# A change to a kernel

A Trainium2 kernel in Tile for eight cores. Each change is traced through the code before it is run; then its result is given, and at the end why.

## The inputs

From the reference program:

~~~python
kernel_name = 'mk_macaron_d1_jaxref_r8_b718cc'
~~~

The reference program's inputs, by name, type and shape, before any split over the cores:

~~~text
L0_attn_x: bfloat16 [8, 256, 128]
L0_attn_W_q: bfloat16 [128, 128]
L0_attn_W_k: bfloat16 [128, 128]
L0_attn_W_v: bfloat16 [128, 128]
L0_attn_W_o: bfloat16 [128, 128]
L0_ffn_gate_w: bfloat16 [8, 128]
L0_ffn_shared_gate: bfloat16 [256, 128]
L0_ffn_shared_up: bfloat16 [256, 128]
L0_ffn_shared_down: bfloat16 [128, 256]
L0_ffn_r_gate: bfloat16 [8, 256, 128]
L0_ffn_r_up: bfloat16 [8, 256, 128]
L0_ffn_r_down: bfloat16 [8, 128, 256]
~~~

## The kernel

This version passes the check below. Lines that stand in the diff are not repeated here, as marked.

~~~python
import math
import numpy as np
from concourse import mybir
A = mybir.AluOpType
F = mybir.ActivationFunctionType
X = mybir.AxisListType.X
BF = mybir.dt.bfloat16
F16 = mybir.dt.float16
F32 = mybir.dt.float32
U32 = mybir.dt.uint32
# ... lines 11 to 18 stand in the diff
    import ml_dtypes
    d = np.arange(H) % 8
    freq = np.exp(-math.log(10000.0) * (2.0 * (d // 2)) / 8.0)
    col = np.arange(256)
    pos = 2 * (col % 128) + col // 128
    ang = freq[:, None] * pos[None, :]
    c = np.cos(ang)
# ... lines 26 to 37 stand in the diff
    pass
def kernel(tc, ins, outs):
    nc = tc.nc
    V, S, P, T = nc.vector, nc.scalar, nc.gpsimd, nc.tensor
    out = outs[0]
    bf_np, f32_np = _tables()
    id_d = nc.inline_tensor(bf_np[0], name="mk_const_id")
    cb_d = nc.inline_tensor(bf_np[1], name="mk_const_cs")
    cf_d = nc.inline_tensor(f32_np, name="mk_const_f32")
    with tc.sbuf_pool(name="w", bufs=1) as wp:
        k = Ctx()
# ... lines 49 to 55 stand in the diff
        sgn = wt("sgn", [128, 2, 128])
        sun = wt("sun", [128, 2, 128])
        sdn = wt("sdn", [128, 256])
        wn = wt("wn", [128, 4, 128])
        sgT = wt("sgT", [128, 1, 256])
        suT = wt("suT", [128, 1, 256])
        sdT = wt("sdT", [128, 2, 128])
        rgT = wt("rgT", [128, 1, 2048])
        ruT = wt("ruT", [128, 1, 2048])
        rdT = wt("rdT", [128, 2, 1024])
        wT = wt("wT", [128, 4, 128])
        xin = ins["L0_attn_x"][:, :, :].rearrange("b t h -> (b t) h")
        nc.sync.dma_start(out=k.x[:], in_=xin.rearrange("(p j) h -> p j h", j=2))
        def tr(t, ap):
            nc.sync.dma_start_transpose(out=t[:], in_=ap)
        tr(ruT, ins["L0_ffn_r_up"][:, :, :].rearrange("e f h -> (e f) h"))
        tr(rgT, ins["L0_ffn_r_gate"][:, :, :].rearrange("e f h -> (e f) h"))
# ... lines 73 to 338 stand in the diff
            )
            cc.wait_inc(recv, 16, acquire=[every[:]])
        nc.sync.dma_start(out=out[:, :, :].rearrange("r (p j) h -> p r (j h)", j=2), in_=every[:])
~~~

## The check

Each version is built for the chip and then run in the instruction-level simulator with its race detector on. The run must end, and the outputs must be finite and agree with the reference within bounds. A version can fail by a data race, a semaphore race, a deadlock, NaN or inf, wrong values, a read of memory that it has not written, or a refusal by the build. The simulator fills memory that was never written with NaN and refuses most reads of bytes that still belong to an earlier tile. Tile gives a tile its slot at its first write; tiles of one tag take their slots in the order in which the code first writes them, while other ready work may be reordered; a deadlock over slots is found when the kernel is built.

## Change 1, to the kernel above

~~~diff
--- before.py
+++ after.py
@@ -11,8 +11,9 @@
 H = 128
 NE = 8
 EPS = 1e-5
-SHIFT = 8.0
-QCLAMP = 100.0
+SAFE = (70.0 * 8.0**0.5) ** 2
+GROUPS = [list(range(8))]
+ET = mybir.EngineType
 def input_shard_spec():
     return {"L0_attn_x": (("core_a", "core_b", "hbm"), None, None)}
 def _tables():
@@ -26,12 +27,16 @@
     s = np.sin(ang) * np.where(d % 2 == 0, -1.0, 1.0)[:, None]
     sc = 8.0**-0.25
     cs = np.stack([c * sc, c * sc, s * sc, s * sc], axis=1).reshape(H, 4 * 256)
+    i = np.arange(H)
     ident = np.eye(H)
-    bf = (ident.astype(ml_dtypes.bfloat16), cs.astype(ml_dtypes.bfloat16))
+    swap = np.eye(H)[i ^ 1]
+    block = (i[:, None] // 8 == i[None, :] // 8).astype(np.float64)
+    idt = np.concatenate([ident, swap, block], axis=1)
+    bf = (idt.astype(ml_dtypes.bfloat16), cs.astype(ml_dtypes.bfloat16))
     jm = np.zeros((H, 4))
     for j in range(4):
         jm[:, j] = (np.arange(H) % 32) // 8 == j
-    f32 = np.concatenate([np.arange(H)[:, None], np.full((H, 1), -SHIFT), jm, np.zeros((H, 2))], axis=1)
+    f32 = np.concatenate([np.arange(H)[:, None], np.zeros((H, 1)), jm, np.zeros((H, 2))], axis=1)
     f32[:, 6:8] = -0.5
     return bf, f32.astype(np.float32)
 class Ctx:
@@ -49,7 +54,7 @@
         def wt(name, shape, dt=BF):
             return wp.tile(shape, dt, name=name)
         k.x = wt("x", [128, 2, H])
-        idt = wt("idt", [128, 128])
+        idt = wt("idt", [128, 384])
         cb = wt("cb", [128, 1024])
         cf = wt("cf", [128, 8], F32)
         gw = wt("gw", [8, H])
@@ -73,266 +78,418 @@
         tr(rdT, ins["L0_ffn_r_down"][:, :, :].rearrange("e h f -> (e h) f"))
         nc.scalar.dma_start(out=idt[:], in_=id_d[:, :])
         nc.scalar.dma_start(out=gw[:], in_=ins["L0_ffn_gate_w"][:, :])
+        P.dma_start(out=cf[:], in_=cf_d[:, :])
         nc.scalar.dma_start(out=sgn[:], in_=ins["L0_ffn_shared_gate"][:, :].rearrange("(f p) h -> p f h", p=128))
         nc.scalar.dma_start(out=sun[:], in_=ins["L0_ffn_shared_up"][:, :].rearrange("(f p) h -> p f h", p=128))
-        P.dma_start(out=cf[:], in_=cf_d[:, :])
-        P.dma_start(out=sdn[:], in_=ins["L0_ffn_shared_down"][:, :])
+        nc.scalar.dma_start(out=sdn[:], in_=ins["L0_ffn_shared_down"][:, :])
         for i, w in enumerate("qkvo"):
-            P.dma_start(out=wn[:, i], in_=ins["L0_attn_W_" + w][:, :])
-        P.dma_start(out=cb[:], in_=cb_d[:, :])
-        ident = idt[:]
+            nc.sync.dma_start(out=wn[:, i], in_=ins["L0_attn_W_" + w][:, :])
+        nc.sync.dma_start(out=cb[:], in_=cb_d[:, :])
+        ident = idt[:, 0:128]
+        swap = idt[:, 128:256]
+        block = idt[:, 256:384]
         ctab = cb[:, 0:512].rearrange("p (a t) -> p a t", a=2)
         stab = cb[:, 512:1024].rearrange("p (a t) -> p a t", a=2)
         iotap = cf[:, 0:1]
         jmask = cf[:, 2:6]
-        shift = cf[:, 1:2]
         mhalf = cf[:, 6:8]
-        wqT, wkT, wvT, woT = (wT[:, i : i + 1] for i in range(4))
-        iota = wt("iota", [128, 1024], F16)
-        P.iota(iota[:], pattern=[[1, 1024]], base=0, channel_multiplier=0, allow_small_or_imprecise_dtypes=True)
+        wqT, wkT, wvT, woT = (wT[:, i] for i in range(4))
+        junk = wt("junk", [128, 512])
+        V.memset(junk[:], 0.0)
         ones = wt("ones", [128, 128])
         V.memset(ones[:], 1.0)
         vaug = wt("vaug", [128, 2, 16, 9])
         V.memset(vaug[:], 1.0)
+        iota = wt("iota", [128, 1024], F16)
+        P.iota(iota[:], pattern=[[1, 1024]], base=0, channel_multiplier=0, allow_small_or_imprecise_dtypes=True)
         gwT = wt("gwT", [128, 8])
         nsg = wt("nsg", [128, 8], F32)
+        gwc = wt("gwc", [8, 128], F32)
+        gws = wt("gws", [8, 1], F32)
+        gwn = wt("gwn", [8, 2, 128])
+        gwT2 = wt("gwT2", [128, 2, 8])
+        wog = wt("wog", [128, 2, 8])
         wsw = wt("wsw", [128, 2, 128])
-        def prep_weights(pp):
-            p1 = pp.tile([128, 4, 128], BF, name="pw1", tag="xe", bufs=2)
-            for f in range(2):
-                T.transpose(p1[:, f], sgn[:, f], ident)
-                T.transpose(p1[:, 2 + f], sun[:, f], ident)
-            S.copy(sgT[:, 0], p1[:, 0:2].rearrange("p a b -> p (a b)"))
-            S.copy(suT[:, 0], p1[:, 2:4].rearrange("p a b -> p (a b)"))
-            p2 = pp.tile([128, 6, 128], BF, name="pw2", tag="xe", bufs=2)
+        m8b = wt("m8b", [128, 2, 8], F32)
+        ixb_ = wt("ixb_", [128, 2, 8], U32)
+        def warm(dst, n):
+            for _ in range(n):
+                T.matmul(dst, lhsT=ident, rhs=junk[:], start=True, stop=True, skip_group_check=True)
+        def stats(sp, xt, n):
+            st = sp.tile([128, 2, 6], F32, name=f"st{n}")
+            mv = sp.tile([128, 2, 2], F32, name=f"mv{n}")
+            rs = sp.tile([128, 2], F32, name=f"rs{n}")
+            nmr = sp.tile([128, 2], F32, name=f"nmr{n}")
+            ve = sp.tile([128, 2], F32, name=f"ve{n}")
+            for j in range(2):
+                V.bn_stats(st[:, j], xt[:, j])
+            for j in range(2):
+                V.bn_aggr(mv[:, j], st[:, j])
+            V.tensor_scalar(ve[:], mv[:, :, 1], EPS, None, A.add)
+            P.tensor_tensor(rs[:], ve[:], mhalf, A.pow)
+            return mv, rs, nmr
+        def normed(sp, xt, mv, rs, nmr, n):
+            y = sp.tile([128, 2, H], BF, name=f"y{n}")
+            V.scalar_tensor_tensor(nmr[:], mv[:, :, 0], -1.0, rs[:], A.mult, A.mult)
+            for j in range(2):
+                S.activation(y[:, j], xt[:, j], F.Identity, bias=nmr[:, j : j + 1], scale=rs[:, j : j + 1])
+            return y
+        def pick(lg, m8, ix):
+            for j in range(2):
+                V.max(m8[:, j], lg[:, j])
+            for j in range(2):
+                V.max_index(ix[:, j], m8[:, j], lg[:, j])
+        def ffn(xt, n, out_dt):
+            first = n == 1
+            with tc.sbuf_pool(name=f"f{n}", bufs=1) as sp, tc.psum_pool(name=f"fp{n}", bufs=1, reuse_waits="tile") as pp:
+                def ps(name, tag, shape, dt=F32):
+                    bufs = {"misc": 1, "xe": 2, "gu": 4, "acc": 1}[tag]
+                    return pp.tile(shape, dt, name=f"{name}{n}", tag=tag, bufs=bufs)
+                def sb(name, shape, dt=BF):
+                    return sp.tile(shape, dt, name=f"{name}{n}")
+                acc = ps("acc", "acc", [128, 2, 256])
+                accf = acc[:].rearrange("p j t -> p (j t)")
+                if first:
+                    m8, ix = sb("m8", [128, 2, 8], F32), sb("ix", [128, 2, 8], U32)
+                    warm(accf, 5)
+                    px = ps("px", "xe", [128, 2, 128], BF)
+                    xT = sb("xT", [128, 2, 128])
+                    for j in range(2):
+                        T.transpose(px[:, j], xt[:, j], ident)
+                    S.copy(xT[:], px[:])
+                    pg = ps("pg", "misc", [128, 8], BF)
+                    T.transpose(pg[:], gw[:], ident[0:8, 0:8])
+                else:
+                    m8, ix = m8b, ixb_
+                mv, rs, nmr = stats(sp, xt, n)
+                if first:
+                    V.tensor_copy(gwT[:], pg[:])
+                    lg = ps("lg", "gu", [128, 3, 8])
+                    for j in range(2):
+                        T.matmul(lg[:, j], lhsT=xT[:, j], rhs=gwT[:], start=True, stop=True)
+                    T.matmul(lg[:, 2], lhsT=ones[:], rhs=gwT[:], start=True, stop=True)
+                    L = sb("L", [128, 2, 8], F32)
+                    V.tensor_scalar(nsg[:], lg[:, 2], -1.0, None, A.mult)
+                    for j in range(2):
+                        V.scalar_tensor_tensor(L[:, j], nsg[:], mv[:, j, 0:1], lg[:, j], A.mult, A.add)
+                    pick(L, m8, ix)
+                key = sb("key", [128, 2], F32)
+                idf = sb("idf", [128, 2], F32)
+                z = sb("z", [128, 2], F32)
+                th = sb("th", [128, 2], F32)
+                rss = sb("rss", [128, 2], F32)
+                D = sb("D", [128, 2, 1024])
+                V.tensor_scalar(key[:], ix[:, :, 0], 128.0, iotap, A.mult, A.add)
+                def onehot(q, j):
+                    c = slice(q * 512, q * 512 + 512)
+                    V.tensor_scalar(D[:, j, c], iota[:, c], key[:, j : j + 1], None, A.is_equal)
+                onehot(0, 0)
+                onehot(0, 1)
+                V.tensor_tensor(z[:], m8[:, :, 0], rs[:], A.mult)
+                S.activation(th[:], z[:], F.Tanh, scale=0.5)
+                y = normed(sp, xt, mv, rs, nmr, n)
+                onehot(1, 0)
+                onehot(1, 1)
+                V.scalar_tensor_tensor(rss[:], th[:], 1.0, rs[:], A.add, A.mult)
+                ys = sb("ys", [128, 2, H])
+                for j in range(2):
+                    V.tensor_scalar(ys[:, j], xt[:, j], mv[:, j, 0:1], rss[:, j : j + 1], A.subtract, A.mult)
+                if first:
+                    p1 = ps("p1", "gu", [128, 4, 128], BF)
+                    for f in range(2):
+                        T.transpose(p1[:, f], sgn[:, f], ident)
+                        T.transpose(p1[:, 2 + f], sun[:, f], ident)
+                    S.copy(sgT[:, 0], p1[:, 0:2].rearrange("p a b -> p (a b)"))
+                    S.copy(suT[:, 0], p1[:, 2:4].rearrange("p a b -> p (a b)"))
+                warm(accf, 4)
+                pT = ps("pT", "misc", [128, 2, 128], BF)
+                yT = sb("yT", [128, 2, 128])
+                for j in range(2):
+                    T.transpose(pT[:, j], y[:, j], ident)
+                S.copy(yT[:], pT[:])
+                yTf = yT[:].rearrange("p j t -> p (j t)")
+                xe = sb("xe", [128, NE, 2, 128])
+                def gather(q):
+                    for j in range(2):
+                        pe = ps("pe", "xe", [128, 4, 128])
+                        T.matmul(pe[:], lhsT=ys[:, j], rhs=D[:, j, q * 512 : q * 512 + 512], start=True, stop=True)
+                        dst = xe[:, q * 4 : q * 4 + 4, j]
+                        if j == 0:
+                            S.activation(dst, pe[:], F.Copy, scale=0.5)
+                        else:
+                            V.tensor_scalar(dst, pe[:], 0.5, None, A.mult)
+                gather(0)
+                gather(1)
+                V.tensor_copy(idf[:], ix[:, :, 0])
+                dg = sb("dg", [128, 2, 128])
+                for j in range(2):
+                    V.tensor_scalar(dg[:, j], ident, idf[:, j : j + 1], None, A.mult)
+                gs = ps("gs", "gu", [128, 2, 256])
+                us = ps("us", "gu", [128, 2, 256])
+                for f in range(2):
+                    T.matmul(gs[:, f], lhsT=sgT[:, 0, f * 128 : f * 128 + 128], rhs=yTf, start=True, stop=True)
+                for f in range(2):
+                    T.matmul(us[:, f], lhsT=suT[:, 0, f * 128 : f * 128 + 128], rhs=yTf, start=True, stop=True)
+                ss = sb("ss", [128, 2, 256])
+                us_ = sb("us_", [128, 2, 256])
+                hs = sb("hs", [128, 2, 256])
+                S.activation(ss[:], gs[:], F.Silu)
+                S.copy(us_[:], us[:])
+                P.tensor_tensor(hs[:], ss[:], us_[:], A.mult)
+                def expand(w, f):
+                    t = ps("r", "gu", [128, 256])
+                    for e in range(NE):
+                        c = e * 256 + f * 128
+                        T.matmul(
+                            t[:], lhsT=w[:, 0, c : c + 128], rhs=xe[:, e].rearrange("p j t -> p (j t)"),
+                            start=(e == 0), stop=(e == NE - 1),
+                        )
+                    return t
+                ixs = sb("ixs", [128, 256])
+                M = sb("M", [128, NE, 256])
+                h = sb("h", [128, 2, 256])
+                sg = sb("sg", [128, 2, 256])
+                hm = sb("hm", [128, NE, 2, 256])
+                def down(w, lh, last=False):
+                    for j in range(2):
+                        T.matmul(
+                            acc[:, j, 0:128], lhsT=lh[:, j * 128 : j * 128 + 128], rhs=w,
+                            start=down.first, stop=last, skip_group_check=True,
+                        )
+                        down.first = False
+                down.first = True
+                order = [0, 1, 6, 2, 3, 4, 7, 5]
+                pool_e = (6, 7)
+                for f in range(2):
+                    g = expand(rgT, f)
+                    S.activation(sg[:, f], g[:], F.Silu)
+                    if f == 0:
+                        ixb = ps("ixb", "misc", [128, 2, 128])
+                        for j in range(2):
+                            T.matmul(ixb[:, j], lhsT=ones[:], rhs=dg[:, j], start=True, stop=True)
+                        V.tensor_copy(ixs[:], ixb[:].rearrange("p j t -> p (j t)"))
+                        for e in range(NE):
+                            V.tensor_scalar(M[:, e], ixs[:], float(e), None, A.is_equal)
+                    u = expand(ruT, f)
+                    if f == 1:
+                        if first:
+                            prep_late(ps)
+                        for e in range(NE):
+                            down(rdT[:, 0, e * 128 : e * 128 + 128], hm[:, e, 0])
+                    V.tensor_tensor(h[:, f], sg[:, f], u[:], A.mult)
+                    for e in order:
+                        eng = P if e in pool_e else V
+                        eng.tensor_tensor(hm[:, e, f], h[:, f], M[:, e], A.mult)
+                    if f == 0:
+                        for fs in range(2):
+                            down(sdT[:, fs], hs[:, fs])
+                for e in order:
+                    down(rdT[:, 1, e * 128 : e * 128 + 128], hm[:, e, 1], e == order[-1])
+                if first:
+                    finish_late()
+                xo = wt(f"xo{n}", [128, 2, H], out_dt)
+                for j in range(2):
+                    V.scalar_tensor_tensor(xo[:, j], acc[:, j, 0:128], 0.5, xt[:, j], A.mult, A.add)
+            return xo
+        late = {}
+        def prep_sd(ps):
+            pass
+        def prep_late(ps):
+            p2 = ps("p2", "xe", [128, 6, 128], BF)
+            p3 = ps("p3", "xe", [128, 2, 128])
             for f in range(2):
                 T.transpose(p2[:, f], sdn[:, f * 128 : f * 128 + 128], ident)
             for i in range(4):
                 T.transpose(p2[:, 2 + i], wn[:, i], ident)
+            for i in range(2):
+                T.matmul(p3[:, i], lhsT=wn[:, i], rhs=swap, start=True, stop=True)
             S.copy(sdT[:], p2[:, 0:2])
-            S.copy(wT[:], p2[:, 2:6])
-        def prep_swap():
+            late.update(p2=p2, p3=p3)
+        def finish_late():
+            S.copy(wT[:], late["p2"][:, 2:6])
+            S.copy(wsw[:], late["p3"][:])
+        def gate_late(pp):
+            V.tensor_reduce(gws[:], gw[:], X, A.add)
+            V.tensor_scalar(gws[:], gws[:], 1.0 / H, None, A.mult)
+            V.tensor_scalar(gwc[:], gw[:], gws[:], None, A.subtract)
+            V.tensor_copy(gwn[:, 0], gwc[:])
+            V.tensor_tensor(gwn[:, 1], gwc[:], gwn[:, 0], A.subtract)
+            pg = pp.tile([128, 2, 8], BF, name="pg2", tag="m", bufs=2)
             for i in range(2):
-                src = wT[:, i].rearrange("p (m two) -> p m two", two=2)
-                dst = wsw[:, i].rearrange("p (m two) -> p m two", two=2)
-                for b in range(2):
-                    P.tensor_copy(dst[:, :, b], src[:, :, 1 - b])
-        def layernorm(sp, xt, n):
-            st = sp.tile([128, 2, 6], F32, name=f"st{n}")
-            mv = sp.tile([128, 2, 2], F32, name=f"mv{n}")
-            ve = sp.tile([128, 2], F32, name=f"ve{n}")
-            rs = sp.tile([128, 2], F32, name=f"rs{n}")
-            y = sp.tile([128, 2, H], BF, name=f"y{n}")
-            for j in range(2):
-                V.bn_stats(st[:, j], xt[:, j])
-            for j in range(2):
-                V.bn_aggr(mv[:, j], st[:, j])
-            P.tensor_scalar(ve[:], mv[:, :, 1], EPS, None, A.add)
-            P.tensor_tensor(rs[:], ve[:], mhalf, A.pow)
-            for j in range(2):
-                V.tensor_scalar(y[:, j], xt[:, j], mv[:, j, 0:1], rs[:, j : j + 1], A.subtract, A.mult)
-            return mv, rs, y
-        def transpose2(sp, pp, y, n, tag, bufs=1):
-            ps = pp.tile([128, 2, 128], BF, name=f"psT{n}", tag=tag, bufs=bufs)
-            yT = sp.tile([128, 2, 128], BF, name=f"yT{n}")
-            for j in range(2):
-                T.transpose(ps[:, j], y[:, j], ident)
-            V.tensor_copy(yT[:], ps[:])
-            return yT
-        def ffn(xt, n, out_dt):
-            xT_raw = None
-            with tc.sbuf_pool(name=f"f{n}", bufs=1) as sp, tc.psum_pool(name=f"fp{n}", bufs=1, reuse_waits="tile") as pp:
-                def ps(name, tag, bufs, shape, dt=F32):
-                    return pp.tile(shape, dt, name=name, tag=tag, bufs=bufs)
-                if n == 1:
-                    pg = ps("pg", "misc", 2, [128, 8], BF)
-                    T.transpose(pg[:], gw[:], ident[0:8, 0:8])
-                    V.tensor_copy(gwT[:], pg[:])
-                    ps8 = ps("ps8", "misc", 2, [128, 8])
-                    T.matmul(ps8[:], lhsT=ones[:], rhs=gwT[:], start=True, stop=True)
-                    V.tensor_scalar(nsg[:], ps8[:], -1.0, None, A.mult)
-                    px = ps("px", "misc", 2, [128, 2, 128], BF)
-                    xT_raw = sp.tile([128, 2, 128], BF, name="xT")
-                    for j in range(2):
-                        T.transpose(px[:, j], xt[:, j], ident)
-                    S.copy(xT_raw[:], px[:])
-                mv, rs, y = layernorm(sp, xt, n)
-                yT = transpose2(sp, pp, y, n, "misc", 2)
-                if n == 1:
-                    prep_weights(pp)
-                lg = ps(f"lg{n}", "misc", 2, [128, 2, 8])
-                L = sp.tile([128, 2, 8], F32, name=f"L{n}")
-                m8 = sp.tile([128, 2, 8], F32, name=f"m8{n}")
-                ix = sp.tile([128, 2, 8], U32, name=f"ix{n}")
-                for j in range(2):
-                    lt = xT_raw[:, j] if xT_raw is not None else yT[:, j]
-                    T.matmul(lg[:, j], lhsT=lt, rhs=gwT[:], start=True, stop=True)
-                if xT_raw is not None:
-                    for j in range(2):
-                        V.scalar_tensor_tensor(L[:, j], nsg[:], mv[:, j, 0:1], lg[:, j], A.mult, A.add)
-                else:
-                    V.tensor_copy(L[:], lg[:])
-                for j in range(2):
-                    V.max(m8[:, j], L[:, j])
-                for j in range(2):
-                    V.max_index(ix[:, j], m8[:, j], L[:, j])
-                key = sp.tile([128, 2], F32, name=f"key{n}")
-                idf = sp.tile([128, 2], F32, name=f"idf{n}")
-                V.tensor_scalar(key[:], ix[:, :, 0], 128.0, iotap, A.mult, A.add)
-                V.tensor_copy(idf[:], ix[:, :, 0])
-                D = sp.tile([128, 2, 1024], BF, name=f"D{n}")
-                dg = sp.tile([128, 2, 128], BF, name=f"dg{n}")
-                for j in range(2):
-                    V.tensor_scalar(D[:, j], iota[:], key[:, j : j + 1], None, A.is_equal)
-                for j in range(2):
-                    V.tensor_scalar(dg[:, j], ident, idf[:, j : j + 1], None, A.mult)
-                ixb = ps(f"ixb{n}", "misc", 2, [128, 2, 128])
-                for j in range(2):
-                    T.matmul(ixb[:, j], lhsT=ones[:], rhs=dg[:, j], start=True, stop=True)
-                ixs = sp.tile([128, 256], BF, name=f"ixs{n}")
-                V.tensor_copy(ixs[:], ixb[:].rearrange("p j t -> p (j t)"))
-                M = sp.tile([128, NE, 256], BF, name=f"M{n}")
-                for e in range(NE):
-                    V.tensor_scalar(M[:, e], ixs[:], float(e), None, A.is_equal)
-                z = sp.tile([128, 2], F32, name=f"z{n}")
-                sc = sp.tile([128, 2], F32, name=f"sc{n}")
-                if xT_raw is not None:
-                    V.tensor_tensor(z[:], m8[:, :, 0], rs[:], A.mult)
-                else:
-                    V.tensor_copy(z[:], m8[:, :, 0])
-                S.activation(sc[:], z[:], F.Tanh, scale=0.5)
-                V.tensor_scalar(sc[:], sc[:], 0.5, 0.5, A.mult, A.add)
-                ys = sp.tile([128, 2, H], BF, name=f"ys{n}")
-                for j in range(2):
-                    V.tensor_scalar(ys[:, j], y[:, j], sc[:, j : j + 1], None, A.mult)
-                acc = ps(f"acc{n}", "acc", 1, [128, 2, 128])
-                gs = ps(f"gs{n}", "gu", 3, [128, 2, 256])
-                us = ps(f"us{n}", "gu", 3, [128, 2, 256])
-                yTf = yT[:].rearrange("p j t -> p (j t)")
-                for f in range(2):
-                    T.matmul(gs[:, f], lhsT=sgT[:, 0, f * 128 : f * 128 + 128], rhs=yTf, start=True, stop=True)
-                for f in range(2):
-                    T.matmul(us[:, f], lhsT=suT[:, 0, f * 128 : f * 128 + 128], rhs=yTf, start=True, stop=True)
-                ss = sp.tile([128, 2, 256], BF, name=f"ss{n}")
-                hs = sp.tile([128, 2, 256], BF, name=f"hs{n}")
-                S.activation(ss[:], gs[:], F.Silu)
-                V.tensor_tensor(hs[:], ss[:], us[:], A.mult)
-                for j in range(2):
-                    for f in range(2):
-                        T.matmul(
-                            acc[:, j], lhsT=hs[:, f, j * 128 : j * 128 + 128], rhs=sdT[:, f],
-                            start=(j == 0 and f == 0), stop=False, skip_group_check=True,
-                        )
-                xe = sp.tile([128, NE, 2, 128], BF, name=f"xe{n}")
-                for q in range(2):
-                    for j in range(2):
-                        pe = ps(f"pe{n}", "xe", 2, [128, 4, 128])
-                        T.matmul(pe[:], lhsT=ys[:, j], rhs=D[:, j, q * 512 : q * 512 + 512], start=True, stop=True)
-                        S.copy(xe[:, q * 4 : q * 4 + 4, j], pe[:])
-                u = ps(f"u{n}", "gu", 3, [128, 2, 256])
-                for e in range(NE):
-                    for f in range(2):
-                        c = e * 256 + f * 128
-                        T.matmul(
-                            u[:, f], lhsT=ruT[:, 0, c : c + 128], rhs=xe[:, e].rearrange("p j t -> p (j t)"),
-                            start=(e == 0 and f == 0), stop=(e == NE - 1), skip_group_check=True,
-                        )
-                h = sp.tile([128, 2, 256], BF, name=f"h{n}")
-                sg = sp.tile([128, 2, 256], BF, name=f"sg{n}")
-                for f in range(2):
-                    g = ps(f"g{n}", "gu", 3, [128, 256])
-                    for e in range(NE):
-                        c = e * 256 + f * 128
-                        T.matmul(
-                            g[:], lhsT=rgT[:, 0, c : c + 128], rhs=xe[:, e].rearrange("p j t -> p (j t)"),
-                            start=(e == 0), stop=(e == NE - 1),
-                        )
-                    S.activation(sg[:, f], g[:], F.Silu)
-                    V.tensor_tensor(h[:, f], sg[:, f], u[:, f], A.mult)
-                hm = sp.tile([128, NE, 2, 256], BF, name=f"hm{n}")
-                for e in range(NE):
-                    eng = P if e in (2, 5) else V
-                    eng.tensor_tensor(hm[:, e], h[:], M[:, e, None, :].broadcast_to([128, 2, 256]), A.mult)
-                order = [0, 1, 3, 4, 2, 6, 7, 5]
-                for e in order:
-                    for j in range(2):
-                        for f in range(2):
-                            T.matmul(
-                                acc[:, j], lhsT=hm[:, e, f, j * 128 : j * 128 + 128], rhs=rdT[:, f, e * 128 : e * 128 + 128],
-                                start=False, stop=(e == order[-1] and f == 1), skip_group_check=True,
-                            )
-                xo = wt(f"xo{n}", [128, 2, H], out_dt)
-                V.scalar_tensor_tensor(xo[:], acc[:], 0.5, xt[:], A.mult, A.add)
-            return xo
+                T.transpose(pg[:, i], gwn[:, i], ident[0:8, 0:8])
+            V.tensor_copy(gwT2[:], pg[:])
+            pw = pp.tile([128, 8], F32, name="pwog", tag="m", bufs=2)
+            for i in range(2):
+                T.matmul(pw[:], lhsT=wn[:, 3], rhs=gwT2[:, i], start=(i == 0), stop=(i == 1))
+            V.tensor_copy(wog[:, 0], pw[:])
+            V.tensor_tensor(wog[:, 1], pw[:], wog[:, 0], A.subtract)
         def attn(xt):
             n = 2
             with tc.sbuf_pool(name="at", bufs=1) as sp, tc.psum_pool(name="ap", bufs=1, reuse_waits="tile") as pp:
-                t1 = sp.tile([128, 2, 256], BF, name="t1")
-                t2 = sp.tile([128, 2, 256], BF, name="t2")
-                q = sp.tile([128, 2, 256], BF, name="qk")
-                qc = sp.tile([128, 2, 256], BF, name="qc")
-                km = sp.tile([128, 4, 256], BF, name="km")
-                E = sp.tile([128, 4, 4, 2, 256], BF, name="E")
-                a = sp.tile([128, 2, H], BF, name="a")
-                mv, rs, y = layernorm(sp, xt, n)
-                yT = transpose2(sp, pp, y, n, "m", 2)
+                def sb(name, shape, dt=BF):
+                    return sp.tile(shape, dt, name=f"a_{name}")
+                def ps(name, tag, shape, dt=F32):
+                    return pp.tile(shape, dt, name=f"p_{name}", tag=tag, bufs={"s": 3, "m": 2}[tag])
+                t1, t2, q, sq = (sb(nm, [128, 2, 256]) for nm in ("t1", "t2", "q", "sq"))
+                km = sb("km", [128, 4, 256])
+                E = sb("E", [128, 4, 4, 2, 256])
+                a = sb("a", [128, 2, H])
+                mv, rs, nmr = stats(sp, xt, n)
+                y = normed(sp, xt, mv, rs, nmr, n)
+                pT = ps("yT", "m", [128, 2, 128], BF)
+                yT = sb("yT", [128, 2, 128])
+                pab = ps("pab", "s", [128, 2, 2, 256])
+                warm(pab[:, 0].rearrange("p a b -> p (a b)"), 3)
+                for j in range(2):
+                    T.transpose(pT[:, j], y[:, j], ident)
+                    V.tensor_copy(yT[:, j], pT[:, j])
                 yTf = yT[:].rearrange("p j t -> p (j t)")
-                pab = pp.tile([128, 2, 2, 256], F32, name="pab", tag="s", bufs=3)
                 for i, w in enumerate((wqT, wkT)):
-                    T.matmul(pab[:, 0, i], lhsT=w[:, 0], rhs=yTf, start=True, stop=True)
+                    T.matmul(pab[:, 0, i], lhsT=w, rhs=yTf, start=True, stop=True)
                 for i in range(2):
                     T.matmul(pab[:, 1, i], lhsT=wsw[:, i], rhs=yTf, start=True, stop=True)
-                pv = pp.tile([128, 2, 128], F32, name="pv", tag="m", bufs=2)
-                for j in range(2):
-                    T.matmul(pv[:, j], lhsT=yT[:, j], rhs=wvT[:, 0], start=True, stop=True)
+                pv = ps("pv", "m", [128, 2, 128])
+                for j in range(2):
+                    T.matmul(pv[:, j], lhsT=yT[:, j], rhs=wvT, start=True, stop=True)
+                S.activation(sq[:], pab[:, 0], F.Square)
+                n2 = ps("n2", "m", [128, 2, 256])
+                T.matmul(n2[:].rearrange("p a t -> p (a t)"), lhsT=block, rhs=sq[:].rearrange("p a t -> p (a t)"), start=True, stop=True)
+                S.copy(vaug[:, :, :, 0:8], pv[:].rearrange("p j (h d) -> p j h d", d=8))
                 V.tensor_tensor(t1[:], ctab, pab[:, 0], A.mult)
                 V.tensor_tensor(t2[:], stab, pab[:, 1], A.mult)
+                nm2 = sb("nm2", [128, 2], F32)
+                pr = sb("pr", [128, 1], F32)
+                bad = sb("bad", [128, 1])
+                jms = sb("jms", [128, 4], F32)
+                V.tensor_reduce(nm2[:], n2[:], X, A.max)
                 V.tensor_tensor(q[:], t1[:], t2[:], A.add)
-                V.tensor_scalar(qc[:], q[:], QCLAMP, -QCLAMP, A.min, A.max)
+                V.tensor_tensor(pr[:], nm2[:, 0:1], nm2[:, 1:2], A.mult)
+                V.scalar_tensor_tensor(jms[:], pr[:].broadcast_to([128, 4]), SAFE, jmask, A.is_le, A.mult)
                 for j in range(4):
-                    V.tensor_scalar(km[:, j], qc[:, 1], jmask[:, j : j + 1], None, A.mult)
-                V.tensor_copy(vaug[:, :, :, 0:8], pv[:].rearrange("p j (h d) -> p j h d", d=8))
-                o = pp.tile([128, 2, 16, 9], F32, name="o", tag="m", bufs=2)
-                first = True
-                for j in range(4):
-                    for gp in range(2):
-                        st = pp.tile([128, 2, 2, 256], F32, name="st", tag="s", bufs=3)
-                        for i in range(2):
-                            for gg in range(2):
-                                r = 32 * (2 * gp + gg)
+                    V.tensor_scalar(km[:, j], q[:, 1], jms[:, j : j + 1], None, A.mult)
+                V.tensor_scalar(bad[:], pr[:], SAFE, None, A.is_le)
+                o = ps("o", "m", [128, 2, 16, 9])
+                begun = [True]
+                def scores(j, gp):
+                    st = ps("st", "s", [128, 2, 2, 256])
+                    for i in range(2):
+                        for gg in range(2):
+                            r = 32 * (2 * gp + gg)
+                            T.matmul(
+                                st[:, gg, i], lhsT=km[r : r + 32, j, i * 128 : i * 128 + 128],
+                                rhs=q[r : r + 32, 0], start=True, stop=True, tile_position=(r, 0),
+                            )
+                    S.activation(E[:, j, 2 * gp : 2 * gp + 2], st[:], F.Exp)
+                def values(j, gp):
+                    for gg in range(2):
+                        g = 2 * gp + gg
+                        for lt in range(2):
+                            for i in range(2):
                                 T.matmul(
-                                    st[:, gg, i], lhsT=km[r : r + 32, j, i * 128 : i * 128 + 128],
-                                    rhs=qc[r : r + 32, 0], start=True, stop=True, tile_position=(r, 0),
+                                    o[:, lt, 4 * g + j], lhsT=E[:, j, g, i, lt * 128 : lt * 128 + 128],
+                                    rhs=vaug[:, i, 4 * g + j], start=begun[0], stop=(i == 1), skip_group_check=True,
                                 )
-                        S.activation(E[:, j, 2 * gp : 2 * gp + 2], st[:], F.Exp, bias=shift)
-                        for gg in range(2):
-                            g = 2 * gp + gg
-                            for lt in range(2):
-                                for i in range(2):
-                                    T.matmul(
-                                        o[:, lt, 4 * g + j], lhsT=E[:, j, g, i, lt * 128 : lt * 128 + 128],
-                                        rhs=vaug[:, i, 4 * g + j], start=first, stop=(i == 1), skip_group_check=True,
-                                    )
-                                    first = False
-                ri = sp.tile([128, 2, 16], F32, name="ri")
+                                begun[0] = False
+                units = [(j, gp) for j in range(4) for gp in range(2)]
+                for u in range(2):
+                    scores(*units[u])
+                hi = sb("xhi", [128, 2, 128])
+                lo = sb("xlo", [128, 2, 128])
+                xT = sb("xT", [128, 4, 128])
+                flag = sb("flag", [1, 1], mybir.dt.int32)
+                for u in range(8):
+                    if u + 2 < 8:
+                        scores(*units[u + 2])
+                    if u == 0:
+                        gate_late(pp)
+                    if u == 2:
+                        pf = ps("flag", "m", [1, 1])
+                        T.matmul(pf[:], lhsT=bad[:], rhs=ones[:, 0:1], start=True, stop=True)
+                        V.tensor_scalar(flag[:], pf[:], 128.0, None, A.subtract)
+                    if u == 3:
+                        V.tensor_copy(hi[:], xt[:])
+                        V.tensor_tensor(lo[:], xt[:], hi[:], A.subtract)
+                        px = ps("px", "m", [128, 4, 128], BF)
+                        for j in range(2):
+                            T.transpose(px[:, j], hi[:, j], ident)
+                            T.transpose(px[:, 2 + j], lo[:, j], ident)
+                        V.tensor_copy(xT[:], px[:])
+                    values(*units[u])
+                lg = ps("lg", "m", [128, 2, 8])
+                lgf = [True]
+                def lmm(j, lhsT, rhs, stop=False):
+                    T.matmul(lg[:, j], lhsT=lhsT, rhs=rhs, start=lgf[0], stop=stop, skip_group_check=True)
+                    lgf[0] = False
+                for j in range(2):
+                    lmm(j, xT[:, j], gwT2[:, 0])
+                    lmm(j, xT[:, j], gwT2[:, 1])
+                    lmm(j, xT[:, 2 + j], gwT2[:, 0])
+                ri = sb("ri", [128, 2, 16], F32)
                 V.reciprocal(ri[:], o[:, :, :, 8])
                 V.tensor_tensor(
                     a[:].rearrange("p j (h d) -> p j h d", d=8), o[:, :, :, 0:8],
                     ri[:, :, :, None].broadcast_to([128, 2, 16, 8]), A.mult,
                 )
-                aT = transpose2(sp, pp, a, "a", "m", 2)
-                po = pp.tile([128, 2, 128], F32, name="pwo", tag="m", bufs=2)
-                for j in range(2):
-                    T.matmul(po[:, j], lhsT=aT[:, j], rhs=woT[:, 0], start=True, stop=True)
+                rv = nc.values_load(flag[:], min_val=-128, max_val=0)
+                with tc.If(rv < 0):
+                    exact(sb, ps, q, a)
+                pT = ps("aT", "s", [128, 2, 128], BF)
+                aT = sb("aT", [128, 2, 128])
+                for j in range(2):
+                    T.transpose(pT[:, j], a[:, j], ident)
+                V.tensor_copy(aT[:], pT[:])
+                po = ps("wo", "s", [128, 2, 128])
+                for j in range(2):
+                    T.matmul(po[:, j], lhsT=aT[:, j], rhs=woT, start=True, stop=True)
+                for j in range(2):
+                    lmm(j, aT[:, j], wog[:, 0])
+                    lmm(j, aT[:, j], wog[:, 1], True)
                 xo = wt("x2", [128, 2, H], F32)
-                V.tensor_tensor(xo[:], xt[:], po[:], A.add)
+                for j in range(2):
+                    V.tensor_tensor(xo[:, j], xt[:, j], po[:, j], A.add)
+                pick(lg, m8b, ixb_)
             return xo
-        x1 = ffn(k.x, 1, F32)
-        prep_swap()
-        x2 = attn(x1)
-        x3 = ffn(x2, 3, BF)
+        def exact(sb, ps, q, a):
+            km = sb("xkm", [128, 4, 256])
+            o = sb("xo", [128, 2, 16, 9], F32)
+            nm = sb("xnm", [128, 1], F32)
+            pr = sb("xpr", [128, 2, 128])
+            prT = sb("xprT", [128, 2, 128])
+            ri = sb("xri", [128, 2, 16], F32)
+            for j in range(4):
+                V.tensor_scalar(km[:, j], q[:, 1], jmask[:, j : j + 1], None, A.mult)
+            for lt in range(2):
+                for j in range(4):
+                    for g in range(4):
+                        hd = 4 * g + j
+                        st = ps("xst", "s", [128, 256])
+                        T.matmul(
+                            st[:], lhsT=q[32 * g : 32 * g + 32, 0, lt * 128 : lt * 128 + 128],
+                            rhs=km[32 * g : 32 * g + 32, j], start=True, stop=True, tile_position=(32 * g, 0),
+                        )
+                        V.tensor_reduce(nm[:], st[:], X, A.max, negate=True)
+                        S.activation(pr[:], st[:].rearrange("p (i t) -> p i t", i=2), F.Exp, bias=nm[:])
+                        pt = ps("xpt", "s", [128, 2, 128], BF)
+                        for i in range(2):
+                            T.transpose(pt[:, i], pr[:, i], ident)
+                        V.tensor_copy(prT[:], pt[:])
+                        po = ps("xpo", "s", [128, 9])
+                        for i in range(2):
+                            T.matmul(po[:], lhsT=prT[:, i], rhs=vaug[:, i, hd], start=(i == 0), stop=(i == 1))
+                        V.tensor_copy(o[:, lt, hd], po[:])
+            V.reciprocal(ri[:], o[:, :, :, 8])
+            V.tensor_tensor(
+                a[:].rearrange("p j (h d) -> p j h d", d=8), o[:, :, :, 0:8],
+                ri[:, :, :, None].broadcast_to([128, 2, 16, 8]), A.mult,
+            )
+        with tc.manual_schedule(engines={ET.PE, ET.Activation, ET.DVE, ET.Pool}):
+            x1 = ffn(k.x, 1, F32)
+            x2 = attn(x1)
+            x3 = ffn(x2, 3, BF)
+            gate = P.nop()
+        tc.hold_ready_signals(GROUPS, gate.ins)
         every = wt("every", [128, 8, 256])
-        with tc.collective(replica_groups=[list(range(8))], shared_outs=[every[:]], sems=1) as cc:
+        with tc.collective(replica_groups=GROUPS, shared_outs=[every[:]], sems=1) as cc:
             (recv,) = cc.sems
             cc.remote_dma_broadcast_einops(
                 every[:], x3[:].rearrange("p j h -> p (j h)"), remote_sem=recv, repeat="R p f -> S p R f"
~~~

### Trace

1. Hunks in order.
 - Constants: `SHIFT`, `QCLAMP` go; `SAFE`, `GROUPS`, `ET` come.
 - `_tables`: `idt` becomes [128, 384] (identity, pair swap, 8-block mask); column 1 of `cf` becomes zeros.
 - `idt` tile widens from 128 to 384 columns.
 - Loads: `cf` moves ahead on Pool; `sdn` moves to the scalar queue, `wn` and `cb` to sync.
 - New tiles: `junk`, `gwc`, `gws`, `gwn`, `gwT2`, `wog`, `m8b`, `ixb_`.
 - `prep_weights`, `prep_swap`, `layernorm`, `transpose2` go; `warm`, `stats`, `normed`, `pick`, `prep_late`, `finish_late`, `gate_late` come. `prep_sd` is an empty body.
 - `ffn` is reordered, tags misc 1, xe 2, gu 4, acc 1.
 - `attn` is rewritten: tags s 3, m 2, router logits for ffn 3, and a conditional `exact`.
 - The three layers run inside `tc.manual_schedule`; a Pool nop gates the collective.

2. PSUM space. ffn: each tile is at most [128, 2, 256] F32 = 2048 bytes, one bank, so 1+2+4+1 = 8 banks. attn: `st` and `pab` are 4096 bytes, two banks, times 3 = 6, plus 2 for m = 8. Both fit exactly.

3. Who writes the new constants before they are read? `ident`, `swap`, `block` are columns 0, 128 and 256 of `idt`, loaded by one DMA of the 384-column array. `concatenate` of three [128, 128] arrays matches. `junk` is memset before `warm` reads it. No gap here.

4. Do PSUM slots cycle in ffn 1 under program order? xe: `px` is read by `S.copy(xT...)`; then four `pe` tiles, each evacuated right after its matmul in code order; then `p2`, `p3`, which stay live until `finish_late`. No later xe tile is needed in that ffn, so nothing waits on them. misc: `pg` is read by `V.tensor_copy(gwT...)`, `pT` by `S.copy(yT...)`, then `ixb`. gu: `lg`, `p1`, `gs`, `us`, then g, u, g, u; the first g reuses the slot of `lg`, whose readers are earlier in the code. Each reader precedes the next first write, so no cycle is seen.

5. The accumulator. `warm(accf, ...)` writes the bank with start=True and nothing reads it. Then `down.first` is True for the first matmul only, j=0. Per the Trainium skill's PSUM page, that flag clears the written bits of the whole bank over the written quadrants, so j=1 at column 256 finds clear bits and overwrites. The sums are sound so far as flags go.

6. The removed block: `prep_weights` filled `sgT`, `suT`, `sdT`, `wT` before any expert work. Where does each go?
 - `sgT`, `suT`: in `ffn`, `if first:` from `p1`, before the `gs` and `us` matmuls. Written first.
 - `wT`, `wsw`: `finish_late()` at the end of ffn 1, read in `attn`. Written first.
 - `sdT`: only `S.copy(sdT[:], p2[:, 0:2])` in `prep_late`. Is that ahead of its readers?

7. Run the f loop in ffn 1.
 - f=0: `g = expand(rgT, 0)`, Silu, `ixb`, `ixs`, the eight `M` masks, `u = expand(ruT, 0)`. The branch `if f == 1:` is skipped, so `prep_late` does not run. Then `h[:, 0]`, `hm[:, e, 0]` for eight e. Then `if f == 0: for fs in range(2): down(sdT[:, fs], hs[:, fs])`: four matmuls with `rhs=w`, that is `sdT[:, 0]` twice and `sdT[:, 1]` twice.
 - f=1: g, Silu, u, then `if first: prep_late(ps)`, which transposes `sdn` into `p2` and only now copies to `sdT`.
 So in ffn 1 the shared down projection reads all of `sdT`, 256 columns per partition, before the code writes it.

8. Could another line fill `sdT` earlier? `prep_sd` would be the natural place by its name, but its body is `pass` and no call to it is printed. The load section has `tr` for `ruT`, `rgT`, `rdT` only; `sdn` is the untransposed weight in another tile. The old writer in `prep_weights` is deleted. No earlier writer remains.

9. Could reordering place the copy ahead of the matmuls? The layers run under `tc.manual_schedule` naming PE, Activation, DVE and Pool, and dependencies are traced in code order: the read at f=0 followed by the write at f=1 is a write-after-read pair, so any ordering edge makes the copy wait for the matmul. On PE the `p2` transposes also come after those matmuls. The reversed order is not available. A read before its first write also concerns a tile that has no slot yet, so the builder may object in its own way; the fact underneath is a read of unwritten bytes.

10. If the run goes on: `sdT` holds NaN in the simulator, and the first `down` would put NaN into `acc[:, 0, 0:128]`. That is downstream of the read.

11. Remaining places. m tag in attn, by first write: `pT`, `pv`, `n2`, `pg2`, `pwog`, `o`, flag, `px`, `lg`. `o` is first written by `values` at u=0, after `gate_late`; it stays live to the normalisation. Before `o`, `pv` and `n2` are live together in the two slots; the rest use the other slot one at a time, each read before the next: `pwog` by the `wog` copies, flag by `V.tensor_scalar(flag...)`, `px` by its copy. Free-pool allocation serves this.

12. Operand rules. Pool touches `hs` from `ss` and `us_`, both SBUF, and `hm` from `h` and `M`, SBUF. Vector ops on PSUM take one PSUM tensor: `t1` with `ctab`, `wog[:, 1]` with `pw` and an SBUF tile. Legal.

13. The guard: `bad` is 1 where safe, summed over 128 partitions, minus 128, so 0 when all are safe and `exact` is skipped. `SAFE` bounds a score by 70, and exp(70) is about 2.5e30, finite in bf16 and F32. `flag` is read through `nc.values_load` after its write. How `tc.If` sits inside the manual schedule cannot be settled from these lines.

14. Weighing. Slots, flags and operands hold in the printed lines. The one certain fault is in ffn 1, the first layer: `down(sdT[:, fs], hs[:, fs])` at f=0 precedes the sole writer of `sdT` at f=1. It is met on every schedule, and earlier than anything in `attn`. A NaN would only follow from it, and a complaint by the builder over the slotless tile is the less likely wording. The forecast is a read of memory that was never written.

Verdict before the run: it reads memory that it has not written, or goes out of bounds (chance of passing: 4 in 100).

### Result

The version read memory that it had not written, or went out of bounds.

~~~text
concourse.bass_interp.WorkerFailure: Worker process crashed during simulation: 1 (exit code 1), 2 (exit code 1), 3 (exit code 1), 4 (exit code 1), 5 (exit code 1), 6 (exit code 1), 7 (exit code 1), 8 (exit code 1)
Worker 1 raised RuntimeError: Attempt to read data for sbuf tensor sdT_108 (id: 17) accessed memory that's uninitialized
(The other workers' errors are in this exception's `raised`, and on stderr.)
~~~

## Trying a fix

Step 7 found this fault. The message's tensor `sdT_108` is the tile `sdT`, read by `down(sdT[:, fs], hs[:, fs])` at f=0; all eight workers crashed. A repair can fill `sdT` before that call; the empty `prep_sd` is the natural home.

~~~diff
--- before.py
+++ after.py
@@ -282,4 +282,6 @@
                         eng.tensor_tensor(hm[:, e, f], h[:, f], M[:, e], A.mult)
                     if f == 0:
+                        if first:
+                            prep_sd(ps)
                         for fs in range(2):
                             down(sdT[:, fs], hs[:, fs])
@@ -294,15 +296,15 @@
         late = {}
         def prep_sd(ps):
-            pass
+            pd = ps("pd", "xe", [128, 2, 128], BF)
+            for f in range(2):
+                T.transpose(pd[:, f], sdn[:, f * 128 : f * 128 + 128], ident)
+            S.copy(sdT[:], pd[:])
         def prep_late(ps):
             p2 = ps("p2", "xe", [128, 6, 128], BF)
             p3 = ps("p3", "xe", [128, 2, 128])
-            for f in range(2):
-                T.transpose(p2[:, f], sdn[:, f * 128 : f * 128 + 128], ident)
             for i in range(4):
                 T.transpose(p2[:, 2 + i], wn[:, i], ident)
             for i in range(2):
                 T.matmul(p3[:, i], lhsT=wn[:, i], rhs=swap, start=True, stop=True)
-            S.copy(sdT[:], p2[:, 0:2])
             late.update(p2=p2, p3=p3)
         def finish_late():
~~~

The transposes and the copy into `sdT` now precede all its readers, and ffn 3 reuses the filled tile. `pd` takes an xe slot after the four `pe` tiles and is copied out before `p2` and `p3` need slots, so the bank total stays 8 and no slot cycle appears. The larger risk is a fault hidden so far in `attn`, above all the `tc.If` inside the manual schedule, which the first layer's failure kept from running. Chance of passing: 72 in 100.

The patched version passed the check.

The run confirms that `sdT` is filled before it is read, and that the `tc.If` inside the manual schedule builds and runs; the patched version was not run on a chip. The patch cures the fault. It gives up part of the delay: the two `sdn` transposes and their copy leave `prep_late` for the f = 0 trip. By reading, the block that fills `p1` would serve too.

## Why change 1 failed

The rule comes from the check: most reads of bytes that were never written are refused, that of `sdT` by these matmuls among them. `sdT` has a single writer in each version. Before the change that was `S.copy(sdT[:], p2[:, 0:2])` in `prep_weights`, called in the first layer ahead of the matmuls that use `sdT`, and this order protected them.

A chip would be harmed too (not run): the transposed weight is not in `sdT` yet, so leftover SBUF bytes would enter `acc`, and the shared term of the first layer would be wrong.

The trace in hindsight. Step 7 decided it by running the f loop and placing the four `sdT` matmuls ahead of `prep_late`; steps 6 and 8 closed off any other writer. The counts recompute: 1+2+4+1 = 8 banks in the ffn, 6+2 = 8 in attn, and 2 × 128 = 256 columns of `sdT`.

Step 9 left open whether the builder would object first; the result settles that it did not, and the simulator refused the read. Step 13 left open how `tc.If` sits in the manual schedule. The patched version leaves that construct and the m slots of step 11 as they were, and it built and ran. Its one new PSUM tile, `pd`, adds a turn to the xe tag of step 4, and that order held too.

To carry over. When a change splits a preparation function and delays part of it into a later loop trip, list each tile it wrote and check that the new writer stands before the first reader in the first trip of the first call.
